# A change to a kernel

A Trainium2 kernel in raw Bass. Each change is traced through the code before it is run; then its result is given, and at the end why.

## The inputs

From the reference program:

~~~python
kernel_name = 'mk_flamingo_gated_d2_seqx_r8_d456e7'
~~~

The reference program's inputs, by name, type and shape:

~~~text
x: float32 [16, 64, 512]
ctx_4096: float32 [16, 64, 512]
g_xattn: float32 [2]
g_ffn: float32 [2]
L0_xattn_Wq: float32 [64, 64]
L0_xattn_bq: float32 [64]
L0_xattn_Wk: float32 [64, 64]
L0_xattn_bk: float32 [64]
L0_xattn_Wv: float32 [64, 64]
L0_xattn_bv: float32 [64]
L0_ffn_gate: float32 [8, 16]
L0_ffn_kernel: float32 [512, 512]
L0_ffn_bias: float32 [512]
L0_ffn_lora_A: float32 [16, 32, 512]
L0_ffn_lora_B: float32 [16, 512, 32]
L0_ffn_lora_A_shared: float32 [32, 512]
L0_ffn_lora_B_shared: float32 [512, 32]
L1_xattn_Wq: float32 [64, 64]
L1_xattn_bq: float32 [64]
L1_xattn_Wk: float32 [64, 64]
L1_xattn_bk: float32 [64]
L1_xattn_Wv: float32 [64, 64]
L1_xattn_bv: float32 [64]
L1_xattn_Wo: float32 [64, 64]
L1_xattn_bo: float32 [64]
L1_ffn_quantized_weights: int8 [512, 512]
L1_ffn_scale_values: float32 [4096, 1]
L1_ffn_bias: float32 [512]
~~~

## The kernel

This version passes the check below. Parts that the changes do not touch are left out, as marked.

~~~python
from contextlib import ExitStack
import concourse.bass as bass
from concourse import mybir
F32 = mybir.dt.float32
F32R = mybir.dt.float32r
I8 = mybir.dt.int8
I32 = mybir.dt.int32
ALU = mybir.AluOpType
ACT = mybir.ActivationFunctionType
AX = mybir.AxisListType
P = 128
C = 64
T = 512
NB = 16
PAIRS = NB * C // P
KC = T // P
H = 8
E = T // H
# ... lines 19 to 21 left out
Q1 = C + 1
def flamingo_two_layers(nc, a, out):
    with ExitStack() as ctx:
        def sb(name, shape, dt=F32):
            return ctx.enter_context(nc.sbuf_tensor(name, shape, dt))
        def ps(name, shape):
            return ctx.enter_context(nc.psum_tensor(name, shape, F32))
        def sem(name):
            return ctx.enter_context(nc.semaphore(name))
        scores = [ps("scores0", [P, 2, T]), ps("scores1", [P, 2, T])]
        bank_a = ps("bank_a", [P, T])
        bank_b = ps("bank_b", [P, T])
        gen = ps("gen", [P, 2, T])
        g6, g7 = gen[:, 0, :], gen[:, 1, :]
        ident = sb("ident", [P, P])
# ... lines 37 to 39 left out
        tg = sb("tg", [P, 4])
        GX0, GX1, GF0, GF1 = range(4)
        wq_twice = sb("wq_twice", [C, 2, C])
        wk_bk = sb("wk_bk", [C, Q1])
        bq0 = sb("bq0", [C, 1])
        m_hi = sb("m_hi", [P, Q1], F32R)
        m_lo = sb("m_lo", [C, Q1], F32R)
        qk_bias = sb("qk_bias", [Q1, 1])
# ... lines 48 to 54 stand in the diff
        bo_col = sb("bo_col", [P, 1])
        kern = sb("kern", [P, KC, T])
        kern_hi = sb("kern_hi", [P, KC, T], F32R)
# ... lines 58 to 62 left out
        gate_t = sb("gate_t", [NL, PAIRS])
        sel_a = sb("sel_a", [NL, KC, 4, R])
        sel_b = sb("sel_b", [NL, NL, PAIRS])
        gate_p = sb("gate_p", [P, 5 * PAIRS])
        eq_r = sb("eq_r", [P, R])
        eq_o = sb("eq_o", [P, PAIRS])
        mix_a = sb("mix_a", [P, KC * PAIRS, R])
        mix_b = sb("mix_b", [P, PAIRS, PAIRS])
# ... lines 71 to 74 left out
        low_b = sb("low_b", [Q1, PAIRS, T])
# ... lines 76 to 82 left out
        x_ln = sb("x_ln", [P, T])
        x_res = sb("x_res", [P, T])
        ctx2 = sb("ctx2", [P, 2, T])
        ca = sb("ca", [Q1, 2, T], F32R)
        cb = sb("cb", [P, 2, T], F32R)
        qa = sb("qa", [Q1, 2, T], F32R)
        qb = sb("qb", [P, 2, T], F32R)
        neg_max = sb("neg_max", [P, 2, KC])
        prob = sb("prob", [P, 2, KC, T])
# ... lines 92 to 99 stand in the diff
        var_eps = [sb(f"var_eps{i}", [P, 1]) for i in range(4)]
        rstd = [sb(f"rstd{i}", [P, 1]) for i in range(4)]
        norm = [sb(f"norm{i}", [P, T]) for i in range(4)]
        ctx1 = sb("ctx1", [P, T])
        xt_hi = sb("xt_hi", [P, KC, P], F32R)
        xt_lo = sb("xt_lo", [P, KC, P], F32R)
        low = sb("low", [Q1, P])
        x2 = sb("x2", [P, T])
        k1t = sb("k1t", [P, KC, P])
        q1t = sb("q1t", [P, KC, P])
        v1 = sb("v1", [P, T])
        head_max = sb("head_max", [P, H])
        shifted = sb("shifted", [P, H, E])
        prob1 = sb("prob1", [P, H, E])
        head_sum = sb("head_sum", [P, H])
        head_rec = sb("head_rec", [P, H])
        prob1t = sb("prob1t", [P, H, E])
        heads = sb("heads", [P, T])
        x3 = sb("x3", [P, T])
        x3b = sb("x3b", [P, T])
        yt_hi = sb("yt_hi", [P, KC, P], F32R)
        yt_lo = sb("yt_lo", [P, KC, P], F32R)
        x4 = sb("x4", [P, T])
# ... lines 123 to 135 left out
        row_bias_done = sem("row_bias_done")
# ... lines 137 to 155 left out
        x_ln_in = sem("x_ln_in")
        x_res_in = sem("x_res_in")
        ctx2_in = sem("ctx2_in")
        ctx1_in = sem("ctx1_in")
        stored = sem("stored")
# ... lines 161 to 164 left out
        ln_done = [sem(f"ln_done{i}") for i in range(4)]
        ca_done = sem("ca_done")
        cb_hi_done = sem("cb_hi_done")
# ... lines 168 to 174 stand in the diff
        row_done = sem("row_done")
        tr_ready = sem("tr_ready")
        exp_done = sem("exp_done")
        half_done = sem("half_done")
        sum_done = sem("sum_done")
        v0_ready = sem("v0_ready")
# ... lines 181 to 186 stand in the diff
        k1_ready = sem("k1_ready")
        k1_done = sem("k1_done")
        v1_ready = sem("v1_ready")
        v1_done = sem("v1_done")
        xt_ready = sem("xt_ready")
        xt_hi_done = sem("xt_hi_done")
        xt_lo_done = sem("xt_lo_done")
        low_a_done = sem("low_a_done")
        low_ready = sem("low_ready")
        low_done = sem("low_done")
# ... lines 197 to 204 left out
        hsum_done = sem("hsum_done")
        hrec_done = sem("hrec_done")
        pt_ready = sem("pt_ready")
        pt_done = sem("pt_done")
        o1_ready = sem("o1_ready")
        heads_done = sem("heads_done")
        wo_ready = sem("wo_ready")
        x3_done = sem("x3_done")
        x3b_done = sem("x3b_done")
        yt_ready = sem("yt_ready")
        yt_hi_done = sem("yt_hi_done")
# ... lines 216 to 222 stand in the diff
        def rows_of(dram, p):
            return dram[bass.ds(p * P, P), :]
        def whole(ap):
            return ap.rearrange("p a b -> p (a b)")
        block = ctx.enter_context(nc.Block())
        def passed(eng):
            eng.sem_inc(waits_passed, 1)
        def run(eng, before, step):
# ... lines 231 to 255 stand in the diff
                sp.dma_start(lora_a[:], a["L0_ffn_lora_A"].rearrange("(c n) r i -> (n r) c i", n=4)).then_inc(w_lora, 16)
                sp.dma_start(lora_b[:], a["L0_ffn_lora_B"].rearrange("n (a o) r -> (n a) o r", a=PAIRS)).then_inc(w_lora, 16)
                sp.dma_start(share_a[:], a["L0_ffn_lora_A_shared"]).then_inc(w_lora, 16)
                sp.dma_start(share_b[:], a["L0_ffn_lora_B_shared"].rearrange("(k p) r -> p k r", p=P)).then_inc(w_lora, 16)
                sp.dma_start(gate_t[:], a["L0_ffn_gate"].rearrange("b n -> n b"), allow_slow_non_contiguous=True).then_inc(w_lora, 16)
                sp.dma_start(low_b[C:Q1], a["L0_ffn_bias"].unsqueeze(0).unsqueeze(0).broadcast_to([1, PAIRS, T])).then_inc(w_lora, 16)
# ... lines 262 to 290 stand in the diff
            def before():
                def load(dst, src):
                    act.dma_start(dst, src).then_inc(w_small, 16)
                for k in range(2):
                    load(wq_twice[:, k, :], a["L0_xattn_Wq"])
                load(wk_bk[:, 0:C], a["L0_xattn_Wk"])
                load(wk_bk[:, C:Q1], a["L0_xattn_bk"].unsqueeze(1))
                load(bq0[:], a["L0_xattn_bq"].unsqueeze(1))
                load(gates[:, 0:2], a["g_xattn"].partition_broadcast(P))
                load(gates[:, 2:4], a["g_ffn"].partition_broadcast(P))
                for n, name in ((V0, "L0_xattn_Wv"), (WQ, "L1_xattn_Wq"), (WK, "L1_xattn_Wk"),
# ... lines 302 to 311 stand in the diff
            def prepare_ffn0():
                act.wait_ge(w_ffn0, 16 * KC)
                nc.scalar.activation(kern_hi[:], kern[:], ACT.Copy).then_inc(kern_hi_done, 1)
                for k in range(KC):
                    act.wait_ge(ae_ready, k + 1)
                    nc.scalar.activation(ae_hi[:, :, k, :], gen[:, k % 2, 0:PAIRS * R].rearrange("p (b r) -> p b r", b=PAIRS),
                                         ACT.Copy).then_inc(ae_hi_done, 1)
                act.wait_ge(sh_ready, 1)
                nc.scalar.activation(low_a_hi[:, :, R:2 * R], g6[:, 0:P].rearrange("p (k r) -> p k r", k=KC),
                                     ACT.Copy).then_inc(ae_hi_done, 1)
            def prepare_ffn1():
# ... lines 323 to 359 stand in the diff
                    act.wait_ge(pt_ready, t)
                    pt = gen[0:E].rearrange("e g (h d) -> e (g h) d", d=P)
# ... lines 362 to 367 stand in the diff
            run(act, before, step)
        @block.tensor
        def _(pe):
            mm = nc.tensor.matmul
            def before():
                pe.wait_ge(w_small, 16 * N_SMALL)
                mm(bank_a[:, 0:Q1], whole(wq_twice[:]), wk_bk[:], start=True, stop=True).then_inc(m_ready, 1)
                mm(bank_b[0:Q1, 0:1], wk_bk[:], bq0[:], start=True, stop=True).then_inc(m_ready, 1)
                pe.wait_ge(pool_const, 1)
                pe.wait_ge(dve_const, 1)
                for n in range(5):
                    last = nc.tensor.transpose(scores[0][:, n // 4, (n % 4) * P:(n % 4) * P + P], diag[:, n, :], ident[:])
                last.then_inc(diag_ready, 1)
            def prepare_ffn0():
                pe.wait_ge(w_lora, 16 * N_LORA)
# ... lines 383 to 386 left out
                mm(g6[:, KC * PAIRS:5 * PAIRS], whole(sel_b[:]), gate_t[:], start=True, stop=True).then_inc(gate_ready, 1)
# ... lines 388 to 420 left out
            def make_qk(t):
                pe.wait_ge(cb_lo_done, t + 1)
                pe.wait_ge(ca_done, t + 1)
# ... lines 424 to 427 left out
                for b in range(2):
                    to = (bank_a, bank_b)[b][0:Q1, :]
                    mm(to, m_hi[:], cb[:, b, :], start=True, stop=False)
                    mm(to, m_lo[:], ca[0:C, b, :], start=False, stop=True).then_inc(qk_ready, 1)
            def natural(t, b, g):
                pe.wait_ge(qa_done, t * 2 + (b + 1))
                if b == 0 and g == 0 and isinstance(t, int) and t == 0:
                    pe.wait_ge(diag_done, 5)
                elif b == 0 and not (isinstance(t, int) and t == 0):
# ... lines 437 to 439 left out
                for j in range(2):
                    c = 2 * g + j
                    last = mm(scores[g][:, j, :], qa[:, b, c * P:c * P + P], ca[:, b, :], start=True, stop=True)
                last.then_inc(nat_ready, 1)
# ... lines 444 to 450 stand in the diff
                    last = nc.tensor.transpose(bank_b[0:1, c * P:c * P + P], neg_max[:, b, c:c + 1], ident[:])
# ... lines 452 to 458 stand in the diff
                    pe.wait_ge(exp_done, t * 4 + (g + 1))
                for j in range(2):
                    c = 2 * g + j
                    mm(scores[g][:, j, :], ca[:, b, c * P:c * P + P], qa[:, b, :], start=True, stop=False)
                    last = mm(scores[g][:, j, :], cb[:, b, c * P:c * P + P], qb[:, b, :], start=False, stop=True)
# ... lines 464 to 470 stand in the diff
                last.then_inc(v0_ready, 1)
            def numerator(t):
                pe.wait_ge(v0_done, t + 1)
                for c in range(KC):
                    if c % 2 == 0:
                        pe.wait_ge(exp_done, t * 4 + (3 + c // 2))
                    for b in range(2):
                        last = mm(bank_a[C * b:C * b + C, :], v0[:, c, C * b:C * b + C], prob[:, b, c, :],
                                  start=(c == 0), stop=(c == KC - 1))
                last.then_inc(num_ready, 1)
            def denominator(t):
                pe.wait_ge(sum_done, t * 2 + 2)
                for b in range(2):
                    last = mm(bank_b[C * b:C * b + C, :], ones[:], prob_sum[:, b, :], start=True, stop=True)
                last.then_inc(den_ready, 1)
            def make_k1(t):
# ... lines 487 to 506 stand in the diff
                pe.wait_ge(low_a_done, t * 2)
# ... lines 508 to 527 stand in the diff
                if Cc:
                    pe.wait_ge(x4_done, t - 1)
                else:
                    pe.wait_ge(low_done, t)
                passed(pe)
                for h in range(H):
                    rows = slice(E * (h % 2), E * (h % 2) + E)
                    for b in range(2):
                        cols = slice(C * b, C * b + C)
                        last = mm(gen[cols, h % 2, (h // 2) * E:(h // 2) * E + E], q1t[rows, h // 2, cols],
                                  k1t[rows, h // 2, cols], start=True, stop=True)
                last.then_inc(s1_ready, 1)
            def turn_probs(t):
                pe.wait_ge(p1_done, t)
                passed(pe)
                for n in range(H):
                    last = nc.tensor.transpose(gen[0:E, n // 4, (n % 4) * P:(n % 4) * P + P], prob1[:, n, :], ident[:])
                last.then_inc(pt_ready, 1)
            def head_values(t):
                pe.wait_ge(pt_done, t * 2)
                passed(pe)
                for h in range(H):
                    n = (h % 2) * (H // 2) + h // 2
                    for b in range(2):
                        rows = slice(C * b, C * b + C)
                        last = mm(g6[rows, h * E:h * E + E], prob1t[rows, n, :], v1[rows, h * E:h * E + E],
                                  start=True, stop=True)
# ... lines 555 to 575 stand in the diff
                    project(t)
                if A:
                    make_qk(t)
                if B:
                    make_v1(t)
                if A:
                    natural(t, 0, 0)
                    natural(t, 0, 1)
                if B:
                    turn_x(t, Cc)
                    low_rank(t)
                if A:
# ... lines 588 to 615 left out
                if B:
                    head_values(t)
                if isinstance(t, int) and t == 0:
                    prepare_ffn0()
                    prepare_ffn1()
            run(pe, before, step)
        @block.vector
        def _(dve):
# ... lines 624 to 628 left out
                v.bn_aggr(mean_var[i][:], stats[i][:]).then_inc(mv_done[i], 1)
            def ln_apply(i, src, count):
# ... lines 631 to 636 stand in the diff
                v.memset(ca[C:Q1].bitcast(F32), 1.0)
                v.memset(low[C:Q1, :], 1.0).then_inc(dve_const, 1)
                dve.wait_ge(m_ready, 1)
                v.tensor_copy(m_hi[:], bank_a[:, 0:Q1]).then_inc(m_hi_done, 1)
                dve.wait_ge(m_ready, 2)
                v.tensor_copy(qk_bias[:], bank_b[0:Q1, 0:1]).then_inc(m_done, 1)
                dve.wait_ge(m_hi_done, 1)
                v.tensor_tensor(m_lo[:], bank_a[0:C, 0:Q1], m_hi[0:C, :].bitcast(F32), ALU.subtract).then_inc(m_done, 2)
                dve.wait_ge(tg_done, 1)
                dve.wait_ge(diag_ready, 1)
                for n in range(5):
                    src = scores[0][:, n // 4, (n % 4) * P:(n % 4) * P + P]
                    if n in (V0, WO):
                        v.tensor_scalar(diag_t[:, n, :], src, tg[:, (GX0 if n == V0 else GX1):][:, 0:1], None,
# ... lines 651 to 657 stand in the diff
                dve.wait_ge(pool_const, 2)
                v.tensor_reduce(eq_r[:], ident[:].rearrange("p (q r) -> p r q", q=4), AX.X, ALU.add).then_inc(gate_done, 1)
                v.tensor_reduce(eq_o[:], ident[:].rearrange("p (n o) -> p o n", n=NL), AX.X, ALU.add).then_inc(gate_done, 1)
                dve.wait_ge(gate_ready, 1)
                v.tensor_copy(gate_p[:], g6[:, 0:5 * PAIRS]).then_inc(gate_done, 1)
                dve.wait_ge(gate_done, 3)
                v.tensor_tensor(mix_a[:], gate_p[:, 0:KC * PAIRS].unsqueeze(2).broadcast_to([P, KC * PAIRS, R]),
                                eq_r[:].unsqueeze(1).broadcast_to([P, KC * PAIRS, R]), ALU.mult).then_inc(mix_done, 1)
                v.tensor_tensor(mix_b[:], gate_p[:, KC * PAIRS:].unsqueeze(2).broadcast_to([P, PAIRS, PAIRS]),
                                eq_o[:].unsqueeze(1).broadcast_to([P, PAIRS, PAIRS]), ALU.mult).then_inc(mix_done, 1)
                for k in range(KC):
                    dve.wait_ge(ae_hi_done, k + 1)
                    v.tensor_tensor(ae_lo[:, :, k, :], gen[:, k % 2, 0:PAIRS * R].rearrange("p (b r) -> p b r", b=PAIRS),
                                    ae_hi[:, :, k, :].bitcast(F32), ALU.subtract).then_inc(ae_lo_done, 1)
                dve.wait_ge(ae_hi_done, KC + 1)
                v.tensor_tensor(low_a_lo[:, :, R:2 * R], g6[:, 0:P].rearrange("p (k r) -> p k r", k=KC),
                                low_a_hi[:, :, R:2 * R].bitcast(F32), ALU.subtract).then_inc(ae_lo_done, 1)
                dve.wait_ge(sh_ready, 2)
                v.tensor_copy(share_bt[R:2 * R, :], g7[0:R, :]).then_inc(sh_done, 1)
                dve.wait_ge(sh_done, 1)
                v.tensor_copy(low_b[R:2 * R], share_bt[R:2 * R, :].unsqueeze(1).broadcast_to([R, PAIRS, T])).then_inc(low_b_done, 1)
# ... lines 679 to 683 left out
                v.tensor_tensor(kern_lo[:], kern[:], kern_hi[:].bitcast(F32), ALU.subtract).then_inc(kern_lo_done, 1)
            def prepare_ffn1():
                dve.wait_ge(w_ffn1, 16 * N_FFN1)
                dve.wait_ge(kern_lo_done, 1)
                for k in range(KC):
                    v.tensor_tensor(kern[:, k, :].rearrange("p (j i) -> p j i", i=QB_),
                                    q8[:, k, :].rearrange("p (j i) -> p j i", i=QB_),
                                    q_scale[:, k, :].unsqueeze(2).broadcast_to([P, T // QB_, QB_]), ALU.mult).then_inc(w1_deq, 1)
                v.tensor_scalar(b1_row[:], b1_row[:], tg[:, GF1:GF1 + 1], None, ALU.mult).then_inc(b1_done, 1)
                for k in range(KC):
                    dve.wait_ge(w1_hi_done, k + 1)
                    v.tensor_tensor(w1_lo[:, k, :], gen[:, k % 2, :], w1_hi[:, k, :].bitcast(F32),
                                    ALU.subtract).then_inc(w1_lo_done, 1)
            def maximum(t, b, g):
                dve.wait_ge(nat_ready, t * 4 + (2 * b + g + 1))
                v.tensor_reduce(neg_max[:, b, 2 * g:2 * g + 2], scores[g][:], AX.X, ALU.max,
                                negate=True).then_inc(max_done, 1)
# ... lines 701 to 725 stand in the diff
                if A:
# ... lines 727 to 741 stand in the diff
                    ln_stats(0, x_ln, t + 1)
                    maximum(t, 1, 0)
                    shift_row(t, 0)
# ... lines 745 to 777 stand in the diff
                    v.tensor_reduce(head_max[:].rearrange("p (g h) -> p g h", g=2), s1, AX.X, ALU.max).then_inc(hmax_done, 1)
                    dve.wait_ge(hmax_done, t)
# ... lines 780 to 805 stand in the diff
            run(dve, before, step)
        @block.gpsimd
        def _(pool):
            g = nc.gpsimd
            def ln_rstd(i, count):
                pool.wait_ge(mv_done[i], count)
                passed(pool)
                g.tensor_scalar(var_eps[i][:], mean_var[i][:, 1:2], EPS, 1.0, ALU.add, ALU.mult).then_inc(eps_done[i], 1)
                pool.wait_ge(eps_done[i], count)
                g.tensor_tensor(rstd[i][:], var_eps[i][:], neg_half[:], ALU.pow).then_inc(rstd_done[i], 1)
            def before():
                g.memset(neg_half[:], -0.5)
                g.memset(ones[:], 1.0)
                g.memset(low_a_hi[:, :, 2 * R:].bitcast(F32), 0.0)
                g.memset(low_a_lo[:, :, 2 * R:].bitcast(F32), 0.0)
                g.memset(sel_a[:], 0.0).then_inc(pool_zero, 1)
                g.memset(sel_b[:], 0.0).then_inc(pool_zero, 1)
                g.memset(ident[:], 0.0).then_inc(pool_zero, 1)
                pool.wait_ge(pool_zero, 3)
                g.affine_select(out=ident[:], in_=ident[:], compare_op=ALU.not_equal, fill=1.0, base=0,
                                pattern=[[-1, P]], channel_multiplier=1).then_inc(pool_const, 1)
                g.affine_select(out=sel_a[:], in_=sel_a[:], compare_op=ALU.not_equal, fill=1.0, base=0,
# ... lines 828 to 834 stand in the diff
                    ln_rstd(3, t - 1)
                if B:
                    if isinstance(t, int) and t == 1:
                        pool.wait_ge(ae_lo_done, 5)
                        pool.wait_ge(ae_hi_done, 5)
                    else:
                        pool.wait_ge(low_ready, t - 1)
                    for full, part in ((ae_hi, low_a_hi), (ae_lo, low_a_lo)):
                        g.tensor_copy(part[:, :, 0:R],
                                      full[:].rearrange("p b k r -> p (b k r)")[:, bass.ds((t - 1) * KC * R, KC * R)]
                                      .rearrange("p (k r) -> p k r", k=KC).bitcast(F32)).then_inc(low_a_done, 1)
                if Cc:
                    pool.wait_ge(x3_done, t - 1)
                    if isinstance(t, int) is False or t == 2:
                        pool.wait_ge(b1_done, 1)
                    g.tensor_tensor(x3b[:], x3[:], b1_row[:], ALU.add).then_inc(x3b_done, 1)
                if A:
                    ln_rstd(0, t + 1)
                if B:
                    ln_rstd(2, t)
                if A:
                    for b in range(2):
                        for k in range(2):
                            pool.wait_ge(exp_done, t * 4 + (2 * b + k + 1))
                            g.tensor_tensor(half[:, b, k, :], prob[:, b, 2 * k, :], prob[:, b, 2 * k + 1, :],
                                            ALU.add).then_inc(half_done, 1)
                        pool.wait_ge(half_done, t * 4 + (2 * b + 2))
                        g.tensor_tensor(prob_sum[:, b, :], half[:, b, 0, :], half[:, b, 1, :], ALU.add).then_inc(sum_done, 1)
# ... lines 863 to 885 left out
~~~

## The check

Each version is built for the chip and then run in the instruction-level simulator with its race detector on. The run must end, and the outputs must be finite and agree with the reference within bounds. A version can fail by a data race, a semaphore race, a deadlock, NaN or inf, wrong values, a read of memory that it has not written, or a refusal by the build. The simulator fills memory that was never written with NaN and refuses most reads of bytes that still belong to an earlier tile. The race detector takes semaphore waits and drains, with what follows from them, as order. Queue order serves between TensorE's matmuls and transposes, except in the row-tile case below; on another engine it does not order a compute instruction's write after an earlier compute instruction's read, whatever the distance. It also counts as data races, when nothing orders them, two engines on one PSUM bank and 32-partition quadrant, reads included; two matmuls from different row tiles of one tiling mode into one bank and quadrant; and two Pool instructions in which different Q7 cores both read or both write the same 16 partitions, the cores being counted from each operand's start partition. A wait on an engine's compute instruction covers its earlier compute instructions. Most reads of SBUF or PSUM bytes last written under another tensor's name are refused, padding included.

## Change 1, to the kernel above

~~~diff
--- before.py
+++ after.py
@@ -48,7 +48,7 @@
         diag = sb("diag", [P, 5, P])
         diag_t = sb("diag_t", [P, 5, P])
         V0, WQ, WK, WV, WO = range(5)
-        bv0_row = sb("bv0_row", [P, 2, C])
+        bv0_col = sb("bv0_col", [P, 1])
         bq1_row = sb("bq1_row", [P, 2, C])
         bk1_row = sb("bk1_row", [P, 2, C])
         bv1_col = sb("bv1_col", [P, 1])
@@ -92,8 +92,9 @@
         half = sb("half", [P, 2, 2, T])
         prob_sum = sb("prob_sum", [P, 2, T])
         v0 = sb("v0", [P, KC, P])
+        den_ln = sb("den_ln", [P, T])
         recip = sb("recip", [P, T])
-        att = sb("att", [P, T])
+        att = den_ln
         x1 = sb("x1", [P, T])
         stats = [sb(f"stats{i}", [P, 6]) for i in range(4)]
         mean_var = [sb(f"mean_var{i}", [P, 2]) for i in range(4)]
@@ -168,7 +169,8 @@
         cb_lo_done = sem("cb_lo_done")
         qk_ready = sem("qk_ready")
         qa_done = sem("qa_done")
-        qb_done = sem("qb_done")
+        qb_hi_done = sem("qb_hi_done")
+        qb_lo_done = sem("qb_lo_done")
         nat_ready = sem("nat_ready")
         max_done = sem("max_done")
         row_ready = sem("row_ready")
@@ -181,6 +183,7 @@
         v0_done = sem("v0_done")
         num_ready = sem("num_ready")
         den_ready = sem("den_ready")
+        den_ln_done = sem("den_ln_done")
         recip_done = sem("recip_done")
         att_done = sem("att_done")
         x1_done = sem("x1_done")
@@ -216,7 +219,7 @@
         yt_lo_done = sem("yt_lo_done")
         f1_ready = sem("f1_ready")
         x4_done = sem("x4_done")
-        N_SMALL, N_LORA, N_FFN1 = 20, 6, 3
+        N_SMALL, N_LORA, N_FFN1 = 21, 6, 3
         x_rows = a["x"].rearrange("b c t -> (b c) t")
         c_rows = a["ctx_4096"].rearrange("b c t -> (b c) t")
         o_rows = out.rearrange("b c t -> (b c) t")
@@ -231,25 +234,21 @@
             before()
             step(0, True, False, False)
             step(1, True, True, False)
-            with eng.Fori(2, PAIRS) as t:
+            with eng.Fori(2, PAIRS - 1) as t:
                 step(t, True, True, True)
+            step(PAIRS - 1, True, True, True, last=True)
             step(PAIRS, False, True, True)
             step(PAIRS + 1, False, False, True)
         @block.sync
         def _(sp):
-            def load_pair(p, first=False):
-                if not first:
-                    sp.wait_ge(cb_lo_done, p)
-                    sp.wait_ge(ca_done, p)
+            def load_ctx2(p):
                 for k in range(2):
                     sp.dma_start(ctx2[C * k:C * k + C],
                                  rows_of(c_rows, p).rearrange("(b c) t -> c b t", b=2)).then_inc(ctx2_in, 16)
-                if not first:
-                    sp.wait_ge(ln_done[0], p)
-                sp.dma_start(x_ln[:], rows_of(x_rows, p)).then_inc(x_ln_in, 16)
             def before():
                 sp.sem_inc(stored, 16)
-                load_pair(0, first=True)
+                load_ctx2(0)
+                sp.dma_start(x_ln[:], rows_of(x_rows, 0)).then_inc(x_ln_in, 16)
                 sp.dma_start(x_res[:], rows_of(x_rows, 0)).then_inc(x_res_in, 16)
                 for c in range(KC):
                     sp.dma_start(kern[:, c, :], a["L0_ffn_kernel"][c * P:c * P + P, :]).then_inc(w_ffn0, 16)
@@ -262,29 +261,26 @@
                 sp.dma_start(q_words[:], a["L1_ffn_quantized_weights"].rearrange("(k p) i -> p k i", p=P)).then_inc(w_ffn1, 16)
                 sp.dma_start(q_scale[:], a["L1_ffn_scale_values"].rearrange("(k p j) u -> p k (j u)", p=P, k=KC)).then_inc(w_ffn1, 16)
                 sp.dma_start(b1_row[:], a["L1_ffn_bias"].partition_broadcast(P)).then_inc(w_ffn1, 16)
-            def step(t, A, B, Cc):
-                if Cc:
-                    sp.wait_ge(x4_done, t - 1)
-                    sp.dma_start(rows_of(o_rows, t - 2), x4[:]).then_inc(stored, 16)
-            def loads(t, A, B, last=False):
-                if A:
-                    if not (isinstance(t, int) and t == 0):
+            def step(t, A, B, Cc, last=False):
+                if A and not last:
+                    sp.wait_ge(cb_lo_done, t + 1)
+                    sp.wait_ge(ca_done, t + 1)
+                    sp.wait_ge(cb_hi_done, t + 1)
+                    load_ctx2(t + 1)
+                if A:
+                    if B:
                         sp.wait_ge(v1_ready, t)
                     sp.dma_start(ctx1[:], rows_of(c_rows, t)).then_inc(ctx1_in, 16)
                 if A and not last:
-                    load_pair(t + 1)
+                    sp.wait_ge(ln_done[0], t + 1)
+                    sp.dma_start(x_ln[:], rows_of(x_rows, t + 1)).then_inc(x_ln_in, 16)
+                if Cc:
+                    sp.wait_ge(x4_done, t - 1)
+                    sp.dma_start(rows_of(o_rows, t - 2), x4[:]).then_inc(stored, 16)
+                if A and not last:
                     sp.wait_ge(x1_done, t + 1)
                     sp.dma_start(x_res[:], rows_of(x_rows, t + 1)).then_inc(x_res_in, 16)
-            before()
-            loads(0, True, False)
-            loads(1, True, True)
-            with sp.Fori(2, PAIRS - 1) as t:
-                loads(t, True, True)
-                step(t, True, True, True)
-            loads(PAIRS - 1, True, True, last=True)
-            step(PAIRS - 1, True, True, True)
-            step(PAIRS, False, True, True)
-            step(PAIRS + 1, False, False, True)
+            run(sp, before, step)
             sp.wait_ge(stored, 16 * (PAIRS + 1))
         @block.scalar
         def _(act):
@@ -302,10 +298,13 @@
                                 (WV, "L1_xattn_Wv"), (WO, "L1_xattn_Wo")):
                     load(diag[0:C, n, 0:C], a[name])
                     load(diag[C:P, n, C:P], a[name])
-                for dst, name in ((bv0_row, "L0_xattn_bv"), (bq1_row, "L1_xattn_bq"), (bk1_row, "L1_xattn_bk")):
+                for k in range(2):
+                    load(bv0_col[C * k:C * k + C, :], a["L0_xattn_bv"].unsqueeze(1))
+                for dst, name in ((bq1_row, "L1_xattn_bq"), (bk1_row, "L1_xattn_bk")):
                     load(dst[:], a[name].unsqueeze(0).unsqueeze(0).broadcast_to([P, 2, C]))
                 act.wait_ge(w_small, 16 * N_SMALL)
                 nc.scalar.activation(tg[:], gates[:], ACT.Tanh).then_inc(tg_done, 1)
+                split_ctx(0)
                 for dst, name in ((bv1_col, "L1_xattn_bv"), (bo_col, "L1_xattn_bo")):
                     for k in range(2):
                         act.dma_start(dst[C * k:C * k + C, :], a[name].unsqueeze(1)).then_inc(w_small, 16)
@@ -323,37 +322,47 @@
                 for k in range(KC):
                     act.wait_ge(w1_ready, k + 1)
                     nc.scalar.activation(w1_hi[:, k, :], gen[:, k % 2, :], ACT.Copy).then_inc(w1_hi_done, 1)
+            def split_ctx(p):
+                act.wait_ge(ctx2_in, p * 32 + 32)
+                if not (isinstance(p, int) and p == 0):
+                    act.wait_ge(tr_ready, p * 4)
+                nc.scalar.activation(cb[:], ctx2[:], ACT.Copy).then_inc(cb_hi_done, 1)
+                nc.scalar.activation(ca[0:C], ctx2[0:C], ACT.Copy).then_inc(ca_done, 1)
             def exponentials(t, b, g):
                 act.wait_ge(tr_ready, t * 4 + (2 * b + g + 1))
                 nc.scalar.activation(prob[:, b, 2 * g:2 * g + 2, :], scores[g][:], ACT.Exp).then_inc(exp_done, 1)
-            def step(t, A, B, Cc):
-                if A:
-                    act.wait_ge(ctx2_in, t * 32 + 32)
-                    if not (isinstance(t, int) and t == 0):
-                        act.wait_ge(tr_ready, t * 4)
-                    nc.scalar.activation(ca[0:C], ctx2[0:C], ACT.Copy).then_inc(ca_done, 1)
+            def step(t, A, B, Cc, last=False):
+                if A:
                     for b in range(2):
                         act.wait_ge(qk_ready, t * 2 + (b + 1))
                         if isinstance(t, int) and t == 0:
                             act.wait_ge(m_done, 2)
                         nc.scalar.activation(qa[:, b, :], (bank_a, bank_b)[b][0:Q1, :], ACT.Identity,
                                              bias=qk_bias[:]).then_inc(qa_done, 1)
+                    for b in range(2):
+                        act.wait_ge(qa_done, t * 2 + (b + 1))
+                        nc.scalar.activation(qb[C:P, b, :], qa[0:C, b, :].bitcast(F32), ACT.Copy).then_inc(qb_hi_done, 1)
                 if isinstance(t, int) and t == 0:
                     act.wait_ge(w_small, 16 * (N_SMALL + 4))
                 if B:
                     act.wait_ge(v1_ready, t)
-                    nc.scalar.activation(v1[:], g6, ACT.Identity, bias=bv1_col[:]).then_inc(v1_done, 1)
+                    nc.scalar.activation(v1[:], g7, ACT.Identity, bias=bv1_col[:]).then_inc(v1_done, 1)
                     act.wait_ge(xt_ready, t)
-                    nc.scalar.activation(whole(xt_hi[:]), g7, ACT.Copy).then_inc(xt_hi_done, 1)
+                    nc.scalar.activation(whole(xt_hi[:]), g6, ACT.Copy).then_inc(xt_hi_done, 1)
                     act.wait_ge(low_ready, t)
-                    nc.scalar.activation(low[0:C, :], g6[0:C, 0:P], ACT.Copy).then_inc(low_done, 1)
+                    nc.scalar.activation(low[0:C, :], g7[0:C, 0:P], ACT.Copy).then_inc(low_done, 1)
                 if Cc:
                     act.wait_ge(yt_ready, t - 1)
-                    nc.scalar.activation(whole(yt_hi[:]), g6, ACT.Copy).then_inc(yt_hi_done, 1)
+                    nc.scalar.activation(whole(yt_hi[:]), g7, ACT.Copy).then_inc(yt_hi_done, 1)
                 if A:
                     for b in range(2):
                         for g in range(2):
+                            if b == 0 and g == 1:
+                                act.wait_ge(v0_ready, t + 1)
+                                nc.scalar.activation(whole(v0[:]), bank_a[:], ACT.Copy).then_inc(v0_done, 1)
                             exponentials(t, b, g)
+                    if not last:
+                        split_ctx(t + 1)
                 if B:
                     act.wait_ge(shift_done, t)
                     nc.scalar.activation(prob1[:], shifted[:], ACT.Exp, scale=float(E) ** -0.5).then_inc(p1_done, 1)
@@ -362,6 +371,11 @@
                     for b in range(2):
                         nc.scalar.activation(prob1t[C * b:C * b + C], pt[:, :, C * b:C * b + C],
                                              ACT.Copy).then_inc(pt_done, 1)
+                if A:
+                    act.wait_ge(den_ready, t + 1)
+                    nc.scalar.activation(den_ln[:], bank_b[:], ACT.Ln).then_inc(den_ln_done, 1)
+                    act.wait_ge(den_ln_done, t + 1)
+                    nc.scalar.activation(recip[:], den_ln[:], ACT.Exp, scale=-1.0).then_inc(recip_done, 1)
                 if isinstance(t, int) and t == 0:
                     prepare_ffn0()
                     prepare_ffn1()
@@ -444,7 +458,7 @@
             def max_rows(t, b):
                 pe.wait_ge(max_done, t * 4 + (2 * b + 2))
                 if b == 0:
-                    pe.wait_ge(qb_done, t * 4 + 4)
+                    pe.wait_ge(qb_lo_done, t * 2 + 2)
                 else:
                     pe.wait_ge(row_done, t * 2 + 1)
                 for c in range(KC):
@@ -452,7 +466,8 @@
                 last.then_inc(row_ready, 1)
             def transposed(t, b, g):
                 pe.wait_ge(row_done, t * 2 + (b + 1))
-                pe.wait_ge(qb_done, t * 4 + (2 * b + 2))
+                pe.wait_ge(qb_lo_done, t * 2 + (b + 1))
+                pe.wait_ge(qb_hi_done, t * 2 + (b + 1))
                 if b == 0:
                     pe.wait_ge(max_done, t * 4 + (g + 3))
                 else:
@@ -464,7 +479,7 @@
                 last.then_inc(tr_ready, 1)
             def make_v0(t):
                 pe.wait_ge(ln_done[0], t + 1)
-                pe.wait_ge(qb_done, t * 4 + 2)
+                pe.wait_ge(qb_lo_done, t * 2 + 1)
                 for c in range(KC):
                     last = mm(bank_a[:, c * P:c * P + P], norm[0][:, c * P:c * P + P], diag_t[:, V0, :],
                               start=True, stop=True)
@@ -487,20 +502,18 @@
                 pe.wait_ge(ctx1_in, t * 16)
                 if isinstance(t, int) and t == 1:
                     pe.wait_ge(w1_lo_done, KC)
-                else:
-                    pe.wait_ge(heads_done, t - 1)
-                for c in range(KC):
-                    last = mm(g6[:, c * P:c * P + P], ctx1[:, c * P:c * P + P], diag_t[:, WK, :], start=True, stop=True)
+                for c in range(KC):
+                    last = mm(g7[:, c * P:c * P + P], ctx1[:, c * P:c * P + P], diag_t[:, WK, :], start=True, stop=True)
                 last.then_inc(k1_ready, 1)
             def make_v1(t):
                 pe.wait_ge(k1_done, t)
-                mm(g6, diag_t[:, WV, :], ctx1[:], start=True, stop=True).then_inc(v1_ready, 1)
+                mm(g7, diag_t[:, WV, :], ctx1[:], start=True, stop=True).then_inc(v1_ready, 1)
             def turn_x(t, Cc):
                 pe.wait_ge(ln_done[1], t)
                 if Cc:
                     pe.wait_ge(x3_done, t - 1)
                 for c in range(KC):
-                    last = nc.tensor.transpose(g7[:, c * P:c * P + P], norm[1][:, c * P:c * P + P], ident[:])
+                    last = nc.tensor.transpose(g6[:, c * P:c * P + P], norm[1][:, c * P:c * P + P], ident[:])
                 last.then_inc(xt_ready, 1)
             def low_rank(t):
                 pe.wait_ge(v1_done, t)
@@ -508,20 +521,20 @@
                 pe.wait_ge(xt_lo_done, t)
                 for c in range(KC):
                     for n, (w, x) in enumerate(((low_a_hi, xt_hi), (low_a_lo, xt_hi), (low_a_hi, xt_lo))):
-                        last = mm(g6[0:Q1 + 1, 0:P], w[:, c, :], x[:, c, :], start=(c == 0 and n == 0),
+                        last = mm(g7[0:Q1 + 1, 0:P], w[:, c, :], x[:, c, :], start=(c == 0 and n == 0),
                                   stop=(c == KC - 1 and n == 2))
                 last.then_inc(low_ready, 1)
             def ffn0(t):
                 for c in range(KC):
                     for n, (x, w) in enumerate(((xt_hi, kern_hi), (xt_hi, kern_lo), (xt_lo, kern_hi))):
-                        mm(g7, x[:, c, :], w[:, c, :], start=(c == 0 and n == 0), stop=False)
+                        mm(g6, x[:, c, :], w[:, c, :], start=(c == 0 and n == 0), stop=False)
                 pe.wait_ge(low_done, t)
-                mm(g7, low[:], low_b[:].rearrange("r b o -> r (b o)")[:, bass.ds((t - 1) * T, T)],
+                mm(g6, low[:], low_b[:].rearrange("r b o -> r (b o)")[:, bass.ds((t - 1) * T, T)],
                    start=False, stop=True).then_inc(f0_ready, 1)
             def make_q1(t):
                 pe.wait_ge(ln_done[2], t)
                 for c in range(KC):
-                    last = mm(g7[:, c * P:c * P + P], norm[2][:, c * P:c * P + P], diag_t[:, WQ, :], start=True, stop=True)
+                    last = mm(g6[:, c * P:c * P + P], norm[2][:, c * P:c * P + P], diag_t[:, WQ, :], start=True, stop=True)
                 last.then_inc(q1_ready, 1)
             def head_scores(t, Cc):
                 pe.wait_ge(q1_done, t)
@@ -555,21 +568,21 @@
                 last.then_inc(o1_ready, 1)
             def project(t):
                 pe.wait_ge(heads_done, t - 1)
-                mm(g7, diag_t[:, WO, :], heads[:], start=True, stop=True).then_inc(wo_ready, 1)
+                mm(g6, diag_t[:, WO, :], heads[:], start=True, stop=True).then_inc(wo_ready, 1)
             def turn_y(t, B):
                 pe.wait_ge(ln_done[3], t - 1)
                 if B:
                     pe.wait_ge(low_done, t)
                 for c in range(KC):
-                    last = nc.tensor.transpose(g6[:, c * P:c * P + P], norm[3][:, c * P:c * P + P], ident[:])
+                    last = nc.tensor.transpose(g7[:, c * P:c * P + P], norm[3][:, c * P:c * P + P], ident[:])
                 last.then_inc(yt_ready, 1)
             def ffn1(t):
                 pe.wait_ge(yt_lo_done, t - 1)
                 for c in range(KC):
                     for n, (x, w) in enumerate(((yt_hi, w1_hi), (yt_hi, w1_lo), (yt_lo, w1_hi))):
-                        last = mm(g6, x[:, c, :], w[:, c, :], start=(c == 0 and n == 0), stop=(c == KC - 1 and n == 2))
+                        last = mm(g7, x[:, c, :], w[:, c, :], start=(c == 0 and n == 0), stop=(c == KC - 1 and n == 2))
                 last.then_inc(f1_ready, 1)
-            def step(t, A, B, Cc):
+            def step(t, A, B, Cc, last=False):
                 if B:
                     make_k1(t)
                 if Cc:
@@ -631,6 +644,9 @@
                 dve.wait_ge(rstd_done[i], count)
                 v.tensor_scalar(norm[i][:], src[:], mean_var[i][:, 0:1], rstd[i][:], ALU.subtract,
                                 ALU.mult).then_inc(ln_done[i], 1)
+            def split_ctx_low(p):
+                dve.wait_ge(cb_hi_done, p + 1)
+                v.tensor_tensor(cb[C:P], ctx2[C:P], cb[C:P].bitcast(F32), ALU.subtract).then_inc(cb_lo_done, 1)
             def before():
                 v.memset(diag[0:C, :, C:P], 0.0)
                 v.memset(diag[C:P, :, 0:C], 0.0)
@@ -651,7 +667,8 @@
                                         ALU.mult).then_inc(diag_done, 1)
                     else:
                         v.tensor_copy(diag_t[:, n, :], src).then_inc(diag_done, 1)
-                v.tensor_scalar(bv0_row[:], bv0_row[:], tg[:, GX0:GX0 + 1], None, ALU.mult).then_inc(row_bias_done, 1)
+                v.tensor_scalar(bv0_col[:], bv0_col[:], tg[:, GX0:GX0 + 1], None, ALU.mult).then_inc(row_bias_done, 1)
+                split_ctx_low(0)
             def prepare_ffn0():
                 dve.wait_ge(w_small, 16 * (N_SMALL + 4))
                 v.tensor_scalar(bo_col[:], bo_col[:], tg[:, GX1:GX1 + 1], None, ALU.mult).then_inc(row_bias_done, 1)
@@ -701,25 +718,24 @@
             def shift_row(t, b):
                 dve.wait_ge(row_ready, t * 2 + (b + 1))
                 v.tensor_tensor(qa[C:Q1, b, :], bank_b[0:1, :], qa[C:Q1, b, :].bitcast(F32), ALU.add).then_inc(row_done, 1)
-            def step(t, A, B, Cc):
+            def step(t, A, B, Cc, last=False):
                 if B:
                     dve.wait_ge(x1_done, t)
                     ln_stats(1, x1, t)
-                if A:
-                    dve.wait_ge(ctx2_in, t * 32 + 32)
-                    if not (isinstance(t, int) and t == 0):
-                        dve.wait_ge(tr_ready, t * 4)
-                    v.tensor_copy(cb[:], ctx2[:]).then_inc(cb_hi_done, 1)
-                    dve.wait_ge(cb_hi_done, t + 1)
-                    v.tensor_tensor(cb[C:P], ctx2[C:P], cb[C:P].bitcast(F32), ALU.subtract).then_inc(cb_lo_done, 1)
+                if Cc:
+                    dve.wait_ge(o1_ready, t - 1)
+                    v.tensor_tensor(heads[:].rearrange("p (h g e) -> p h g e", g=2, e=E),
+                                    g6.rearrange("p (h g e) -> p h g e", g=2, e=E),
+                                    head_rec[:].rearrange("p (g h) -> p h g", g=2).unsqueeze(3).broadcast_to([P, H // 2, 2, E]),
+                                    ALU.mult).then_inc(heads_done, 1)
                 if B:
                     ln_apply(1, x1, t)
                     dve.wait_ge(k1_ready, t)
-                    v.tensor_tensor(k1t[:], g6.rearrange("p (k m) -> p k m", k=KC),
+                    v.tensor_tensor(k1t[:], g7.rearrange("p (k m) -> p k m", k=KC),
                                     whole(bk1_row[:]).unsqueeze(1).broadcast_to([P, KC, P]), ALU.add).then_inc(k1_done, 1)
                 if Cc:
                     dve.wait_ge(wo_ready, t - 1)
-                    v.scalar_tensor_tensor(out=x3[:], in0=g7, scalar=bo_col[:], in1=x2[:], op0=ALU.add,
+                    v.scalar_tensor_tensor(out=x3[:], in0=g6, scalar=bo_col[:], in1=x2[:], op0=ALU.add,
                                            op1=ALU.add).then_inc(x3_done, 1)
                     dve.wait_ge(x3_done, t - 1)
                     ln_stats(3, x3, t - 1)
@@ -727,15 +743,14 @@
                     for b in range(2):
                         dve.wait_ge(qa_done, t * 2 + (b + 1))
                         v.scalar_tensor_tensor(out=qb[0:C, b, :], in0=(bank_a, bank_b)[b][0:C, :], scalar=qk_bias[0:C, :],
-                                               in1=qa[0:C, b, :].bitcast(F32), op0=ALU.add, op1=ALU.subtract).then_inc(qb_done, 1)
-                        v.tensor_copy(qb[C:P, b, :], qa[0:C, b, :].bitcast(F32)).then_inc(qb_done, 1)
+                                               in1=qa[0:C, b, :].bitcast(F32), op0=ALU.add, op1=ALU.subtract).then_inc(qb_lo_done, 1)
                 if Cc:
                     ln_apply(3, x3, t - 1)
                 if A:
                     maximum(t, 0, 0)
                 if B:
                     dve.wait_ge(xt_hi_done, t)
-                    v.tensor_tensor(whole(xt_lo[:]), g7, whole(xt_hi[:]).bitcast(F32), ALU.subtract).then_inc(xt_lo_done, 1)
+                    v.tensor_tensor(whole(xt_lo[:]), g6, whole(xt_hi[:]).bitcast(F32), ALU.subtract).then_inc(xt_lo_done, 1)
                 if A:
                     maximum(t, 0, 1)
                     dve.wait_ge(x_ln_in, t * 16 + 16)
@@ -745,33 +760,27 @@
                     maximum(t, 1, 1)
                 if Cc:
                     dve.wait_ge(yt_hi_done, t - 1)
-                    v.tensor_tensor(whole(yt_lo[:]), g6, whole(yt_hi[:]).bitcast(F32), ALU.subtract).then_inc(yt_lo_done, 1)
+                    v.tensor_tensor(whole(yt_lo[:]), g7, whole(yt_hi[:]).bitcast(F32), ALU.subtract).then_inc(yt_lo_done, 1)
                 if A:
                     ln_apply(0, x_ln, t + 1)
                     shift_row(t, 1)
                 if B:
                     dve.wait_ge(f0_ready, t)
-                    v.scalar_tensor_tensor(out=x2[:], in0=g7, scalar=tg[:, GF0:GF0 + 1], in1=x1[:], op0=ALU.mult,
+                    v.scalar_tensor_tensor(out=x2[:], in0=g6, scalar=tg[:, GF0:GF0 + 1], in1=x1[:], op0=ALU.mult,
                                            op1=ALU.add).then_inc(x2_done, 1)
                     dve.wait_ge(x2_done, t)
                     ln_stats(2, x2, t)
-                if A:
-                    dve.wait_ge(v0_ready, t + 1)
-                    if isinstance(t, int) and t == 0:
-                        dve.wait_ge(row_bias_done, 1)
-                    v.tensor_tensor(v0[:], bank_a[:].rearrange("p (k m) -> p k m", k=KC),
-                                    whole(bv0_row[:]).unsqueeze(1).broadcast_to([P, KC, P]), ALU.add).then_inc(v0_done, 1)
                 if B:
                     ln_apply(2, x2, t)
                 if Cc:
                     dve.wait_ge(f1_ready, t - 1)
                     dve.wait_ge(x3b_done, t - 1)
                     dve.wait_ge(stored, t * 16 - 16)
-                    v.scalar_tensor_tensor(out=x4[:], in0=g6, scalar=tg[:, GF1:GF1 + 1], in1=x3b[:], op0=ALU.mult,
+                    v.scalar_tensor_tensor(out=x4[:], in0=g7, scalar=tg[:, GF1:GF1 + 1], in1=x3b[:], op0=ALU.mult,
                                            op1=ALU.add).then_inc(x4_done, 1)
                 if B:
                     dve.wait_ge(q1_ready, t)
-                    v.tensor_tensor(q1t[:], g7.rearrange("p (k m) -> p k m", k=KC),
+                    v.tensor_tensor(q1t[:], g6.rearrange("p (k m) -> p k m", k=KC),
                                     whole(bq1_row[:]).unsqueeze(1).broadcast_to([P, KC, P]), ALU.add).then_inc(q1_done, 1)
                     dve.wait_ge(s1_ready, t)
                     s1 = gen[:, :, 0:H // 2 * E].rearrange("p g (h e) -> p g h e", e=E)
@@ -780,26 +789,23 @@
                     v.tensor_tensor(shifted[:].rearrange("p (g h) e -> p g h e", g=2), s1,
                                     head_max[:].rearrange("p (g h) -> p g h", g=2).unsqueeze(3).broadcast_to([P, 2, H // 2, E]),
                                     ALU.subtract).then_inc(shift_done, 1)
+                if A and not last:
+                    split_ctx_low(t + 1)
+                if B:
                     dve.wait_ge(p1_done, t)
                     v.tensor_reduce(head_sum[:], prob1[:], AX.X, ALU.add).then_inc(hsum_done, 1)
                     dve.wait_ge(hsum_done, t)
                     v.reciprocal(head_rec[:], head_sum[:]).then_inc(hrec_done, 1)
                 if A:
-                    dve.wait_ge(den_ready, t + 1)
-                    v.reciprocal(recip[:], bank_b[:]).then_inc(recip_done, 1)
                     dve.wait_ge(recip_done, t + 1)
                     dve.wait_ge(num_ready, t + 1)
                     v.tensor_tensor(att[:], bank_a[:], recip[:], ALU.mult).then_inc(att_done, 1)
                     dve.wait_ge(att_done, t + 1)
                     dve.wait_ge(x_res_in, t * 16 + 16)
-                    v.tensor_tensor(x1[:], att[:], x_res[:], ALU.add).then_inc(x1_done, 1)
-                if B:
-                    dve.wait_ge(o1_ready, t)
-                    dve.wait_ge(hrec_done, t)
-                    v.tensor_tensor(heads[:].rearrange("p (h g e) -> p h g e", g=2, e=E),
-                                    g6.rearrange("p (h g e) -> p h g e", g=2, e=E),
-                                    head_rec[:].rearrange("p (g h) -> p h g", g=2).unsqueeze(3).broadcast_to([P, H // 2, 2, E]),
-                                    ALU.mult).then_inc(heads_done, 1)
+                    if isinstance(t, int) and t == 0:
+                        dve.wait_ge(row_bias_done, 1)
+                    v.scalar_tensor_tensor(out=x1[:], in0=att[:], scalar=bv0_col[:], in1=x_res[:], op0=ALU.add,
+                                           op1=ALU.add).then_inc(x1_done, 1)
                 if isinstance(t, int) and t == 0:
                     prepare_ffn0()
                     prepare_ffn1()
@@ -828,7 +834,7 @@
                                 pattern=[[-4, KC], [-1, 4], [0, R]], channel_multiplier=1)
                 g.affine_select(out=sel_b[:], in_=sel_b[:], compare_op=ALU.not_equal, fill=1.0, base=0,
                                 pattern=[[-1, NL], [0, PAIRS]], channel_multiplier=1).then_inc(pool_const, 1)
-            def step(t, A, B, Cc):
+            def step(t, A, B, Cc, last=False):
                 if B:
                     ln_rstd(1, t)
                 if Cc:
~~~

### Trace

1. The hunks, in order.
 - `bv0_row` [P,2,C] becomes `bv0_col` [P,1].
 - `den_ln` is added and `att = den_ln`.
 - `qb_done` splits into `qb_hi_done` and `qb_lo_done`; `den_ln_done` is new; `N_SMALL` goes from 20 to 21.
 - `run` peels `step(PAIRS - 1, ..., last=True)`. SP now uses `run`, with ctx2, ctx1, x_ln, store and x_res in a new order.
 - ACT takes over the hi split of ctx (`split_ctx`), the `qb[C:P]` copies, the `v0` evacuation and the reciprocal as Ln then Exp.
 - PE waits follow the new names. g6 and g7 are swapped in k1, v1, x turn, low rank, ffn0, q1, project, y turn and ffn1; `make_k1` loses `heads_done`.
 - DVE gets `split_ctx_low`, and loses `cb` hi, the `qb` copy, `v0` and `recip`. `heads` moves to the start of the next step under `if Cc`, losing `dve.wait_ge(hrec_done, t)`. `x1` becomes a fused op with `bv0_col`.
 - Pool only gains the `last` argument.

2. Small loads. The old count had three broadcast rows. Now there are two halves of `bv0_col` plus two rows, one DMA more, so 21 agrees. `bv0_col` is scaled on DVE before its first use, and `row_bias_done` is waited on at t=0. The bias can follow normalisation, since the probabilities sum to one: att + bv0·gate + x_res. The output rows of `bank_a` are C*b + channel, and both 64-row halves of `bv0_col` are loaded.

3. ctx split. Pair 0: ACT waits `ctx2_in` 32, writes `cb` (cb_hi_done 1) and `ca` (1); DVE waits cb_hi 1 and writes `cb[C:P]`. Pair p=t+1: SP waits cb_lo, ca and cb_hi at t+1 before refilling ctx2, so all readers are done. ACT then waits ctx2_in and `tr_ready` p*4, which covers PE's reads of `cb` and `ca`. With PAIRS=8, pair 7 is split in step 6 and step 7 skips the split on all three engines. Counts end at 8 everywhere.

4. qa and qb. DVE's `qb[0:C]` waits `qa_done`, so ACT and DVE do not meet in one bank. ACT's `qb[C:P]` waits the same. `transposed` waits both new semaphores at t*2+b+1. The next `qa` write follows `qk_ready`, issued by PE after those waits. `max_rows` (bank_b) needs qb_lo 2t+2, and `make_v0` (bank_a) needs 2t+1. Both close.

5. v0 on ACT before `exponentials(t,0,1)`: a cycle? `v0_ready` needs ln_done[0] at t+1, which stands on DVE after `maximum(t,1,1)`. That maximum needs `natural(t,1,1)`, and `transposed(t,0,g)` waits max_done t*4+g+3, so the b=1 natural products precede the b=0 transposed ones and need no exponential of this step. The position of the `make_v0` call is in lines left out. A call after `transposed(t,1,1)` would close a cycle through exp_done 4t+2; the printed lines do not show such a place, so nothing rests on it.

6. Ln and Exp. `den_ln` is written by ACT after `den_ready` t+1 and read after `den_ln_done`; DVE overwrites it as `att` after `recip_done`, which covers the Exp's read. At t+1 ACT's next Ln follows den_ready, whose PE predecessor `make_v0` waited for a DVE ln_apply queued after x1. The denominator lies between 1 and 512, so Ln is finite. It is one tensor object, so no foreign name arises. The waits in `make_qk` that free bank_a and bank_b are in left-out lines.

7. Swapped banks. At t=2, k1 goes into g7: earlier g7 readers include ACT's prob transposes, waited on by `head_values` through pt_done, and low, whose low_done was waited on. `project` writes g6 after heads_done t-1. `turn_x` waits x3_done, DVE's read of g6. `low_rank` (g7) waits v1_done. `turn_y` (g7) waits low_done. `make_q1` (g6) waits ln_done[2], after x2's read. `head_scores` waits q1_done and x4_done. At t=1 w1_lo_done covers the preparation. These hold.

8. SP order in a middle step, t=3: ctx2 of pair 4, v1_ready 3 then ctx1, ln_done[0] 4 then x_ln, x4_done 2 then the store, x1_done 4 then x_res. Each wait's producer stands in step 3 or earlier and needs only loads issued before it. DVE's `stored` wait 16*2 is met by the initial 16 and one store.

9. `heads` and `head_rec`. The writer is `v.reciprocal(head_rec[:], head_sum[:]).then_inc(hrec_done, 1)` and the reader is `heads`, in the next step, after only `dve.wait_ge(o1_ready, t - 1)`. What replaces the removed wait? In steps 1 to 7, A holds: after the reciprocal DVE issues att and waits `att_done`, t+1, and a wait on an engine's compute instruction covers its earlier compute instructions. Reciprocals 1 to 7 are therefore ordered before heads in steps 2 to 8.

10. Now t=8, `step(PAIRS, False, True, True)`. DVE's tail is: wait p1_done 8, head_sum, wait hsum_done 8, reciprocal into `head_rec`. The A block is skipped. `step(9, False, False, True)` begins: B is false, then wait o1_ready 8, then `heads` reads `head_rec`. No wait on any DVE instruction at or after the reciprocal lies between them, and they are neighbours in the DVE queue.

11. Does o1_ready 8 imply the reciprocal? It comes from `head_values`, which waits pt_done 16. ACT raises that after pt_ready 8, which PE raises after `p1_done` 8, which ACT raises after shift_done 8. The chain forks from DVE before head_sum and never returns to it. The printed bodies of `turn_probs` and `head_values` contain no wait on hrec_done. The only unseen part is the order of calls, and whichever it is, `heads` would need a wait that follows the reciprocal.

12. Could queue order serve? The Trainium skill, on its VectorE page, says the DRAIN does not make a same-engine read-after-write safe, and that a small statistic read by the next DVE op comes back stale without a semaphore. Between DVE's compute instructions the detector counts waits and drains only, with what follows from them, and none that covers the reciprocal stands here.

13. Weighing. The certain fault is the unordered write and read of `head_rec` across steps 8 and 9, on every schedule. A cycle through v0 remains possible only through unseen call order. The forecast is a data race in the drain-out of the pipeline, on the last pair.

Verdict before the run: it fails with a data race (chance of passing: 6 in 100).

### Result

The version failed with a data race.

~~~text
RaceCondition: Single-core race (core 0)
READ(head_rec) without proper synchronization with prior op WRITE(head_rec) which is DVE instruction #313, but this READ is only synchronized with DVE instructions through #312.
Prior Instruction I-1757 : DVE Reciprocal wait:S[hsum_done]>=8 out=[dt.float32@head_rec_set:[[8, 128], [1, 8]]] in=[dt.float32@head_sum_set:[[8, 128], [1, 8]]]  update:S[hrec_done]++1
Current Instruction I-1759 : DVE TensorTensor wait:S[o1_ready]>=8 out=[dt.float32@heads_set:[[512, 128], [1, 512]]] in=[dt.float32@gen_set:[[1024, 128], [1, 512]], dt.float32@head_rec_set:[[8, 128], [1, 4], [4, 2], [0, 64]]] op=AluOpType.mult  update:S[heads_done]++1
~~~

## Trying a fix

Steps 9 and 10 of the trace found this fault. DVE #313 is the Reciprocal of t=8, waiting S[hsum_done]>=8. I-1759 is `heads` of step 9, whose only wait, S[o1_ready]>=8, reaches DVE only through #312. The repair must supply the moved wait as `hrec_done` at t - 1.

~~~diff
--- before.py
+++ after.py
@@ -725,4 +725,5 @@
                 if Cc:
                     dve.wait_ge(o1_ready, t - 1)
+                    dve.wait_ge(hrec_done, t - 1)
                     v.tensor_tensor(heads[:].rearrange("p (h g e) -> p h g e", g=2, e=E),
                                     g6.rearrange("p (h g e) -> p h g e", g=2, e=E),
~~~

The reciprocal of step t raises `hrec_done` to t, so step t + 1 waits for exactly that count: 1 in step 2 and 8 in step 9. The producer always stands earlier in the DVE queue, so no cycle can arise. The run had already reached the last step before it stopped, which speaks against an earlier deadlock. What remains is a later race in step 9 or wrong values in the moved bias or the Ln and Exp reciprocal; both look unlikely. Chance of passing: 90 in 100.

The patched version passed the check.

The run confirms that with this wait the patched version passes: no race, no deadlock, and values within bounds; it was not run on a chip. One sentence before the patch is inexact: the chain behind `o1_ready` leaves DVE at `shift_done`, before `head_sum`. The message's #312 is `head_sum`, which DVE's own wait for `hsum_done` covers. The patch cures the fault. It puts the dropped wait back at the new place of `heads` and keeps the rest of the change. In steps 2 to 8 `att_done` already gave this order, so the wait adds none there; in step 9 it is the one that counts. The printed lines show no second place to mend.

## Why change 1 failed

The deciding rule is in the check's text: waits and drains give order, and DVE queue order does not. Before the change, `dve.wait_ge(hrec_done, t)` stood directly before `heads` in the same step and protected the pair in every B step, the last one included.

The Trainium skill's VectorE page says a same-engine read-after-write without a semaphore can read stale data. Here the `o1_ready` wait passes through PE and ACT work and may leave time enough, so harm on a chip is possible but unsettled.

The trace in hindsight. The forecast was right, and by the true cause. Steps 9 to 11 decided it, and they hold. Step 5 left open where `make_v0` is called, and step 6 left the waits in `make_qk` to lines left out; the patched version keeps those lines and passes, so neither a cycle there nor a missing bank wait shows in the simulator.

To carry over. When a consumer moves across a pipeline step and loses its wait on a same-engine producer, list what else orders the pair in each peeled step, above all the drain-out steps where the block holding the accidental wait is switched off.
